# A change to a kernel

A Trainium2 kernel in raw Bass. Each change is traced through the code before it is run; then its result is given, and at the end why.

## The inputs

From the reference program:

~~~python
kernel_name = 'mk_lm_tower_d2_tok_ids256_r4_ddc9a3'
~~~

The reference program's inputs, by name, type and shape:

~~~text
x: int32 [32, 512]
L0_tok_token_W: float32 [128, 64]
L0_tok_pe: float32 [128, 64]
L0_attn_Wq: float32 [64, 64]
L0_attn_Wk: float32 [64, 64]
L0_ffn_route_id: int32 [64]
L0_ffn_Wi: float32 [128, 64]
L0_ffn_bi: float32 [128]
L0_ffn_Wr: float32 [2, 16, 128, 128]
L0_ffn_br: float32 [2, 16, 128]
L0_ffn_Ws: float32 [2, 1, 128, 128]
L0_ffn_bs: float32 [2, 1, 128]
L0_ffn_Wo: float32 [64, 128]
L0_ffn_bo: float32 [64]
L1_attn_Wq: float32 [64, 64]
L1_attn_bq: float32 [64]
L1_attn_Wk: float32 [64, 64]
L1_attn_bk: float32 [64]
L1_attn_Wv: float32 [64, 64]
L1_attn_bv: float32 [64]
L1_attn_Wo: float32 [64, 64]
L1_attn_bo: float32 [64]
L1_ffn_Wg: float32 [64, 8]
L1_ffn_bg: float32 [8]
L1_ffn_W1: float32 [8, 64, 128]
L1_ffn_b1: float32 [8, 128]
L1_ffn_W2: float32 [8, 128, 64]
L1_ffn_b2: float32 [8, 64]
~~~

## The kernel

This version passes the check below. Parts that the changes do not touch are left out, as marked.

~~~python
from contextlib import ExitStack
import numpy as np
import concourse.bass as bass
from concourse import mybir
F32 = mybir.dt.float32
F32R = mybir.dt.float32r
BF16 = mybir.dt.bfloat16
I32 = mybir.dt.int32
ALU = mybir.AluOpType
ACT = mybir.ActivationFunctionType
AX = mybir.AxisListType.X
P = 128
NSEQ, SEQ, D = 32, 512, 64
NT = SEQ // P
HID = 128
# ... lines 16 to 19 left out
EPS = 1e-5
LOAD = 4
# ... lines 22 to 25 left out
HIGHS, LOWS = 6, 5
# ... lines 27 to 29 left out
WROW = HID + 1
NONE, TAKEN = -3e38, 3e38
OFF = -(2.0 ** 100)
SPLIT = [("wq1", P), ("wk1", P), ("wi", HID), ("w1", NEXP1 * HID)]
HEAD = [("tok", D), ("pe", D), ("iota", 1), ("row", 1)]
PLAIN = [("wg", NEXP1), ("b2", D), ("w2", NEXP1 * D),
         ("sel", NEXP1 * HID), ("wq0", P), ("wk0", P), ("wv", P), ("wo1", D), ("bvc", P),
# ... lines 37 to 44 left out
class NormSignals:
    def __init__(self, sem, tag):
        self.xh_done = sem(f"{tag}_xh_done")
        self.sqsum_ready = sem(f"{tag}_sqsum_ready")
        self.sum_ready = sem(f"{tag}_sum_ready")
        self.xc_ready = sem(f"{tag}_xc_ready")
        self.sq_ready = sem(f"{tag}_sq_ready")
        self.var_ready = sem(f"{tag}_var_ready")
        self.xs_ready = sem(f"{tag}_xs_ready")
        self.xt_ready = sem(f"{tag}_xt_ready")
        self.x2_ready = sem(f"{tag}_x2_ready")
        self.h_done = sem(f"{tag}_h_done")
class AttentionSignals(NormSignals):
    def __init__(self, sem, tag):
        super().__init__(sem, tag)
        self.k2_ready = sem(f"{tag}_k2_ready")
        self.v_ready = sem(f"{tag}_v_ready")
# ... lines 62 to 78 left out
class RoutedSignals(NormSignals):
    def __init__(self, sem, tag):
# ... lines 81 to 83 left out
        self.h0_ready = sem(f"{tag}_h0_ready")
# ... lines 85 to 91 left out
class MixtureSignals(NormSignals):
    def __init__(self, sem, tag):
        super().__init__(sem, tag)
        self.xh_ready = sem(f"{tag}_xh_ready")
        self.g_ps = sem(f"{tag}_g_ps")
        self.mk_ready = sem(f"{tag}_mk_ready")
        self.b2_ps = sem(f"{tag}_b2_ps")
        self.mt_ps = sem(f"{tag}_mt_ps")
        self.m2_ready = sem(f"{tag}_m2_ready")
        self.u_ps = sem(f"{tag}_u_ps")
        self.gelu_ready = sem(f"{tag}_gelu_ready")
        self.high_ready = sem(f"{tag}_high_ready")
        self.low_dve = sem(f"{tag}_low_dve")
        self.low_pool = sem(f"{tag}_low_pool")
        self.down_ps = sem(f"{tag}_down_ps")
        self.h_half = sem(f"{tag}_h_half")
# ... lines 108 to 115 stand in the diff
        body(pair * 2 + 1, 1)
    for i in range(last, NSEQ):
        body(i, i % 2)
def known(i):
    return isinstance(i, int)
def has(i):
    return not known(i) or i < NSEQ
def tower_kernel(nc, tokens, route, pack, experts, out, ids_dram, pos_dram):
    at, width = columns()
    n_split = at[SPLIT[-1][0]][1]
    n_head = at[HEAD[-1][0]][1]
    with ExitStack() as ctx:
        def sb(name, shape, dt=F32):
            return ctx.enter_context(nc.sbuf_tensor(name, shape, dt))
        def ps(name):
            return ctx.enter_context(nc.psum_tensor(name, [P, 512], F32))
# ... lines 132 to 134 left out
        W = sb("W", [P, width])
        WH = sb("WH", [P, n_split], F32R)
        WL = sb("WL", [P, n_split], F32R)
        WR = sb("WR", [P, 2, NG, NLAY0 * WROW])
        WS = sb("WS", [P, NLAY0 * WROW])
        WC = sb("WC", [P, 2, NG, NLAY0 * WROW])
        AH = sb("AH", [P, P], F32R)
        AL = sb("AL", [P, P], F32R)
        VHL = sb("VHL", [P, 2 * D], F32R)
# ... lines 144 to 164 left out
        posb = sb("posb", [ROWS, 2, LOAD, SEQ], BF16)
        OH = sb("OH", [P, 2, SEQ], BF16)
        OP = sb("OP", [ROWS, 2, SEQ], BF16)
        stat = sb("stat", [P, 2, 4, NT])
        var = sb("var", [P, NT])
        XC = sb("XC", [P, 2, NT, D])
        SQ = sb("SQ", [P, NT, D])
        XN = sb("XN", [P, 2, NT, D])
        XS = sb("XS", [P, 2, NT, 2 * D], F32R)
# ... lines 174 to 179 left out
        PT = sb("PT", [P, 2, NT, SEQ])
# ... lines 181 to 183 left out
        OT = sb("OT", [P, 2, SEQ])
# ... lines 185 to 190 left out
        GL = sb("GL", [P, NEXP1, SEQ], F32R)
# ... lines 192 to 196 left out
        MK = sb("MK", [P, NT, P])
        bank = [ps(f"bank{k}") for k in range(8)]
        def w(name, rows=P):
            a, b = at[name]
            return W[0:rows, a:b]
# ... lines 202 to 209 left out
        def hb(i):
            return H[:, bass.ds(i, 1), :, :].rearrange("p a t d -> p (a t) d")
        def over(ap, n):
            return ap.unsqueeze(2).to_broadcast([P, NT, n])
        tok_in, head_in, pack_in, route_in = sem("tok_in"), sem("head_in"), sem("pack_in"), sem("route_in")
        high_set, low_set = sem("high_set"), sem("low_set")
        routed_in = [sem("routed_in0"), sem("routed_in1")]
        ids_out, pos_out, ids_in, pos_in, stored = sem("ids_out"), sem("pos_out"), [sem("ids_in0"), sem("ids_in1")], [sem("pos_in0"), sem("pos_in1")], sem("stored")
        dve_chain = sem("dve_chain")
        mean_done, sigma_done, xn_done = sem("mean_done"), sem("sigma_done"), sem("xn_done")
        consts_set, ids_ready, pos_ready, parts_ready, prod_ready, prod_read = (
            sem("consts_set"), sem("ids_ready"), sem("pos_ready"), sem("parts_ready"), sem("prod_ready"), sem("prod_read"))
        oh_ready, op_ready, emb_ready, h0_ready = sem("oh_ready"), sem("op_ready"), sem("emb_ready"), sem("h0_ready")
        a0, a1 = AttentionSignals(sem, "a0"), AttentionSignals(sem, "a1")
        f0, f1 = RoutedSignals(sem, "f0"), MixtureSignals(sem, "f1")
        block = ctx.enter_context(nc.Block())
        @block.sync
        def _(sp):
# ... lines 228 to 235 stand in the diff
            sp.wait_ge(pos_ready, 1)
            sp.dma_start(pos_dram.rearrange("s (p t) -> p s t", t=NT),
                         posn[:, :].rearrange("p (s t) -> p s t", t=NT)).then_inc(pos_out, 16)
            sp.wait_ge(ids_out, 16)
            sp.wait_ge(pos_out, 16)
            def load_ids(k, par):
                if k >= 2:
                    sp.wait_ge(op_ready, (k - 1) * LOAD)
                rows = slice(k * LOAD, (k + 1) * LOAD)
                sp.dma_start(idb[:, par, :, :],
# ... lines 246 to 252 stand in the diff
                if not known(i) or i >= 2:
                    sp.wait_ge(f0.wc_ready, i - 1)
                for g in range(NG):
                    expert = sp.value_load(route_sb[0:1, bass.ds(i * NG + g, 1)], min_val=0, max_val=NEXP0 - 1)
                    sp.dma_start(WR[:, par, g, :],
                                 experts[bass.ds(expert, 1), :, :].rearrange("a p n -> p (a n)"))\
                        .then_inc(routed_in[par], 16)
            sp.wait_ge(route_in, 16)
            sweep(sp, load_experts)
            out_rows = out.rearrange("b (p t) d -> p b (t d)", t=NT)
            def store(i, par):
                sp.wait_ge(f1.h_done, i + 1)
                sp.dma_start(out_rows[:, bass.ds(i, 1), :],
                             H[:, bass.ds(i, 1), :, :].rearrange("p a t d -> p a (t d)")).then_inc(stored, 16)
            sweep(sp, store)
            sp.wait_ge(stored, 16 * NSEQ)
        @block.gpsimd
        def _(pool):
            pl = nc.gpsimd
            pl.memset(half[:, :], -0.5).then_inc(consts_set, 1)
            pl.memset(ninv[:, :], -1.0 / D).then_inc(consts_set, 1)
            pl.memset(V1[:, :, :, :], 1.0).then_inc(consts_set, 1)
            pl.memset(f32(K2[:, :, :]), 1.0).then_inc(consts_set, 1)
# ... lines 276 to 314 stand in the diff
            lows = [(WL[:, 0:a], W[:, 0:a], WH[:, 0:a]),
                    (WL[0:D, a:b], W[0:D, a:b], WH[0:D, a:b]),
                    (W2[:, :, D:2 * D], w("w2").rearrange("p (e d) -> p e d", e=NEXP1), W2[:, :, 0:D]),
                    (B2[:, D:2 * D], w("b2"), B2[:, 0:D]),
# ... lines 319 to 343 stand in the diff
            sc_ = nc.scalar
            def embed(i, par):
# ... lines 346 to 351 stand in the diff
                     (WL[D:P, a:b], W[D:P, at["sel"][0]:at["sel"][1]]),
                     (W2[:, :, 0:D], w("w2").rearrange("p (e d) -> p e d", e=NEXP1)),
# ... lines 354 to 362 stand in the diff
                    act.wait_ge(s.st_ps, i * NT - 4)
                sc_.activation(X2[:, par, :], bank[0][:, :], ACT.Copy).then_inc(s.x2_ready, 1)
            def evac_o(s, src, rows, i, par):
                if s is f1:
                    act.wait_ge(s.down_ps, i * NEXP1 + NEXP1)
                else:
                    act.wait_ge(s.o_ps, i + 1)
                if not known(i) or i >= 2:
                    act.wait_ge(s.back_ps, i - 1)
                if s is f0:
                    ins = sc_.activation(OT[0:rows, par, :], src[0:rows, :], ACT.Identity, bias=w("bo0", D))
                else:
                    ins = sc_.activation(OT[0:rows, par, :], src[0:rows, :], ACT.Copy)
                ins.then_inc(s.ot_ready, 1)
            def attention(s, layer):
                def evac_q(i, par):
                    act.wait_ge(s.q_ps, i + 1)
                    if layer == 0:
                        sc_.activation(QH[:, par, :], bank[1][:, :], ACT.Copy).then_inc(s.qh_ready, 1)
                    else:
                        sc_.activation(QH[:, par, :], bank[1][:, :], ACT.Identity,
                                       bias=w("bq")).then_inc(s.qh_ready, 1)
                        act.wait_ge(s.k_ps, i + 1)
                        sc_.activation(KS[:, par, :], bank[3][:, :], ACT.Identity,
                                       bias=w("bk")).then_inc(s.kh_ready, 1)
                evac_x(s, 0, 0)
                evac_q(0, 0)
                evac_x(s, 1, 1)
                def body(i, par):
                    if not known(i) or i >= 1:
                        evac_o(s, bank[6], D + 1, i - 1, 1 - par)
                    act.wait_ge(s.m_ps, i + 1)
                    sc_.activation(Q2[D:D + 1, par, :], bank[7][D:D + 1, :], ACT.Copy).then_inc(s.m_ready, 1)
                    if has(i + 1):
                        evac_q(i + 1, 1 - par)
                    for kt in range(NT):
                        act.wait_ge(s.st_ps, i * NT + (kt + 1))
                        if kt == 0 and (not known(i) or i >= 2):
                            act.wait_ge(s.o_ps, i - 1)
                        sc_.activation(PT[:, par, kt, :], bank[4 + kt % 2][:, :], ACT.Exp,
                                       scale=SCALE).then_inc(s.e_ready, 1)
                    if has(i + 2):
                        evac_x(s, i + 2, par)
                sweep(act, body)
                evac_o(s, bank[6], D + 1, NSEQ - 1, 1)
            attention(a0, 0)
            act.wait_ge(a0.h_done, NSEQ)
            def ffn0_in(i, par):
                act.wait_ge(f0.wi_ps, i + 1)
                sc_.activation(F0[:, par, :], bank[1][:, :], ACT.Relu, bias=w("bi")).then_inc(f0.h0_ready, 1)
# ... lines 413 to 415 left out
            def ffn0(i, par):
                if has(i + 2):
                    evac_x(f0, i + 2, par)
                if has(i + 1):
# ... lines 420 to 430 left out
            sweep(act, ffn0)
            evac_o(f0, bank[4], D, NSEQ - 2, 0)
            evac_o(f0, bank[4], D, NSEQ - 1, 1)
            act.wait_ge(f0.h_done, NSEQ)
            attention(a1, 1)
            act.wait_ge(a1.h_done, NSEQ)
# ... lines 437 to 445 left out
            def gelu(i, e):
# ... lines 447 to 450 left out
                sc_.activation(G[:, e, :], bank[3 + e % 2][:, :], ACT.Gelu,
                               bias=W[:, at["b1"][0] + e:at["b1"][0] + e + 1]).then_inc(f1.gelu_ready, 1)
            def ffn1(i, par):
# ... lines 454 to 456 left out
                if has(i + 1):
# ... lines 458 to 462 left out
                if has(i + 2):
                    evac_x(f1, i + 2, par)
            sweep(act, ffn1)
            evac_o(f1, bank[6], P, NSEQ - 1, 1)
        @block.vector
        def _(dve):
            v = nc.vector
            count = [0]
            def link(ins):
                count[0] += 1
                ins.then_inc(dve_chain, 1)
                dve.wait_ge(dve_chain, count[0])
# ... lines 475 to 480 left out
            count[0] += 1
            dve.wait_ge(dve_chain, count[0])
# ... lines 483 to 487 left out
            link(v.tensor_tensor_scan(carry[:, :], pad[:, :], sep[:, :], 0.0, ALU.mult, ALU.max))
            link(v.tensor_tensor(skip[:, 1:], pad[:, 1:], carry[:, :-1], ALU.mult))
            link(v.tensor_scalar(kept[:, :], skip[:, :], -1.0, 1.0, ALU.mult, ALU.add))
            link(v.tensor_tensor_scan(run[:, :], inner[:, :], kept[:, :], 0.0, ALU.mult, ALU.add))
            link(v.scalar_tensor_tensor(pos[:, :], skip[:, :], -2.0 * NSEQ, run[:, :], ALU.mult, ALU.add))
            v.tensor_scalar(posn[:, :].rearrange("p (s t) -> p s t", t=NT), by_step(pos[:, :]), -1.0, None,
                            ALU.add).then_inc(pos_ready, 1)
# ... lines 495 to 497 left out
            tables = W[:, a:a + 2 * D].rearrange("p (a d) -> p a d", a=2)
            link(v.tensor_copy(T3[:, :, 0, :], tables))
            link(v.tensor_tensor(rest[:, :, :], tables, T3[:, :, 0, :], ALU.subtract))
            link(v.tensor_copy(T3[:, :, 1, :], rest[:, :, :]))
            link(v.tensor_tensor(T3[:, :, 2, :], rest[:, :, :], T3[:, :, 1, :], ALU.subtract))
            for k in range(PARTS):
                rows = slice(k * NSEQ, (k + 1) * NSEQ)
                v.tensor_copy(TP[rows, :], T3[rows, 1, k, :]).then_inc(parts_ready, 1)
            def one_hots(i, par):
                at_ = (i // LOAD) % 2, i % LOAD
                if i % LOAD == 0:
                    dve.wait_ge(ids_in[at_[0]], 16 * (i // (2 * LOAD) + 1))
                    dve.wait_ge(pos_in[at_[0]], 16 * (i // (2 * LOAD) + 1))
                if i >= 2:
                    dve.wait_ge(emb_ready, i - 1)
                v.tensor_scalar(OH[:, par, :].rearrange("k (t p) -> k t p", t=NT),
                                idb[:, at_[0], at_[1], :].rearrange("k (p t) -> k t p", t=NT),
                                w("iota"), None, ALU.is_equal).then_inc(oh_ready, 1)
# ... lines 516 to 521 stand in the diff
                v.tensor_copy(VHL[:, 0:D], bank[6][:, 0:D])
                v.tensor_copy(WS[:, :], w("ws"))
                link(v.tensor_copy(AH[:, :], bank[5][:, 0:P]))
                for l in range(NLAY0):
                    v.tensor_tensor(WS[:, l * WROW:l * WROW + HID], WS[:, l * WROW:l * WROW + HID],
                                    w("ident"), ALU.add)
                v.tensor_tensor(VHL[:, D:2 * D], bank[6][:, 0:D], f32(VHL[:, 0:D]), ALU.subtract)
# ... lines 529 to 551 stand in the diff
                dve.wait_ge(s.xs_ready, i + 1)
                dve.wait_ge(consts_set, CONSTS)
                v.tensor_copy(V1[:, par, :, 0:D], XN[:, par, :, :]).then_inc(s.v_ready, 1)
            def copy_k(s, keys, made, i, par):
                dve.wait_ge(made, i + 1)
                if not known(i) or i >= 2:
# ... lines 558 to 564 stand in the diff
                    if layer == 0:
                        v.tensor_tensor(Q2[0:D, par, :], bank[1][0:D, :], f32(QH[0:D, par, :]),
                                        ALU.subtract).then_inc(s.ql_ready, 1)
                        return
                    v.scalar_tensor_tensor(Q2[0:D, par, :], bank[1][0:D, :], w("bq", D), f32(QH[0:D, par, :]),
                                           ALU.add, ALU.subtract).then_inc(s.ql_ready, 1)
                    dve.wait_ge(s.kh_ready, i + 1)
                    a = at["bk"][0]
                    v.scalar_tensor_tensor(KS[D:P, par, :], bank[3][D:P, :], W[D:P, a:a + 1],
                                           f32(KS[D:P, par, :]), ALU.add, ALU.subtract).then_inc(s.kl_ready, 1)
                    dve.wait_ge(s.v_ps, i + 1)
                    o = bank[2][:, :].rearrange("p (t a d) -> p t a d", t=NT, a=2)
                    v.tensor_tensor(V1[:, par, :, 0:D], o[:, :, 0, :],
                                    VB[:, :].unsqueeze(1).to_broadcast([P, NT, D]), ALU.add).then_inc(s.vh_done, 1)
                    dve.wait_ge(s.vh_done, i + 1)
                    v.tensor_tensor(V1[:, par, :, 0:D], o[:, :, 1, :], V1[:, par, :, 0:D],
                                    ALU.add).then_inc(s.v_ready, 1)
                def maxima(i, par):
                    for t in range(NT):
                        dve.wait_ge(s.s_ps, i * NT + (t + 1))
                        v.tensor_reduce(nmax[:, par, t:t + 1], bank[2 + t % 2][:, :], axis=AX, op=ALU.max,
                                        negate=True).then_inc(s.max_ready, 1)
                def finish(i, par):
                    o = bank[7][:, :].rearrange("p (t d) -> p t d", t=NT)
                    dve.wait_ge(s.back_ps, i + 1)
                    c = base + i * 2
                    v.reciprocal(rec[:, :], o[:, :, D]).then_inc(dve_chain, 1)
                    dve.wait_ge(dve_chain, c + 1)
# ... lines 593 to 617 stand in the diff
                    if not known(i) or i >= 1:
                        finish(i - 1, 1 - par)
                    if has(i + 1):
                        maxima(i + 1, 1 - par)
# ... lines 622 to 628 stand in the diff
                if not known(i) or i >= 2:
                    dve.wait_ge(f0.l1_ps, i - 1)
                    dve.wait_ge(f0.h1_ready, i - 1)
                    dve.wait_ge(f0.h2_ready, i - 1)
                dve.wait_ge(routed_in[par], i * (8 * NG) + (16 - 8 * par) * NG)
                for g in range(NG):
                    ins = v.tensor_tensor(WC[:, par, g, :], WR[:, par, g, :], WS[:, :], ALU.add)
                ins.then_inc(f0.wc_ready, 1)
            def group(ap, g):
                return ap.rearrange("k (t g p) -> k g t p", t=NT, g=NG)[:, g, :, :]
            def layer1(i, par):
                dve.wait_ge(f0.l1_ps, i + 1)
                for g in range(NG):
                    ins = v.tensor_scalar(group(F2[:, par, :], g), group(bank[3][:, :], g),
                                          WC[:, par, g, WROW + HID:WROW + HID + 1], 0.0, ALU.add, ALU.max)
                ins.then_inc(f0.h2_ready, 1)
            def add_back(s, i):
                dve.wait_ge(s.back_ps, i + 1)
# ... lines 647 to 658 stand in the diff
                    layer1(i - 1, 1 - par)
                if has(i + 1):
                    experts_of(i + 1, 1 - par)
            sweep(dve, ffn0)
            add_back(f0, NSEQ - 3)
            layer1(NSEQ - 1, 1)
# ... lines 665 to 671 stand in the diff
            v.memset(g16[:, :, :], NONE).then_inc(dve_chain, 1)
            dve.wait_ge(dve_chain, link_base + 1)
            base1 = link_base + 1
            def gate_sum(i):
                c = base1 + i * GATE
                dve.wait_ge(f1.g_ps, i + 1)
                o = bank[1][:, 0:NT * 2 * NEXP1].rearrange("p (t a e) -> p t a e", t=NT, a=2)
                v.tensor_tensor(gs[:, :, :], o[:, :, 0, :],
                                w("bg").unsqueeze(1).to_broadcast([P, NT, NEXP1]), ALU.add).then_inc(dve_chain, 1)
                dve.wait_ge(dve_chain, c + 1)
                v.tensor_tensor(g16[:, :, 0:NEXP1], o[:, :, 1, :], gs[:, :, :], ALU.add).then_inc(dve_chain, 1)
            def gate_sort(i, meanwhile):
                dve.wait_ge(dve_chain, base1 + i * GATE + 2)
                meanwhile()
                for t in range(NT):
                    v.max(top[:, t, :], g16[:, t, 0:NEXP1]).then_inc(dve_chain, 1)
# ... lines 688 to 695 left out
            def gate_masks(i):
# ... lines 697 to 700 left out
                v.tensor_scalar(MK[:, :, D:D + NEXP1], took[:, :, 0:NEXP1], TAKEN / 2, -1.0,
                                ALU.is_lt, ALU.mult).then_inc(dve_chain, 1)
# ... lines 703 to 705 left out
                dve.wait_ge(f1.x2_ready, i + 1)
                if not known(i) or i >= 2:
                    dve.wait_ge(f1.b2_ps, i - 1)
                    dve.wait_ge(f1.u_ps, i * NEXP1 - NEXP1)
                v.tensor_copy(K2[0:D, par, :], f32(X2[0:D, par, :])).then_inc(f1.xh_ready, 1)
            def high(i, e):
                dve.wait_ge(f1.gelu_ready, i * NEXP1 + (e + 1))
                if not known(i) or i >= 1:
                    dve.wait_ge(f1.down_ps, i * NEXP1 + (e - 7))
                v.tensor_copy(GH[:, e, :], G[:, e, :]).then_inc(f1.high_ready, 1)
            def low(i, e):
                dve.wait_ge(f1.high_ready, i * NEXP1 + (e + 1))
                v.tensor_tensor(GL[:, e, :], G[:, e, :], f32(GH[:, e, :]), ALU.subtract).then_inc(f1.low_dve, 1)
            def add_halves(i):
                dve.wait_ge(f1.back_ps, i + 1)
                o = bank[7][:, :].rearrange("p (t d) -> p t d", t=NT)
# ... lines 722 to 728 stand in the diff
            gate_choose(0, lambda: None)
            gate_masks(0)
            def ffn1(i, par):
                if has(i + 4):
                    norm_sum(f1, i + 4, par)
                if not known(i) or i >= 2:
                    add_halves(i - 2)
                high(i, 0)
                if has(i + 1):
                    gate_sum(i + 1)
                low(i, 0)
                if has(i + 1):
                    gate_sort(i + 1, lambda: high(i, 1))
                else:
                    high(i, 1)
                if has(i + 1):
                    gate_choose(i + 1, lambda: high(i, 2))
                else:
                    high(i, 2)
                low(i, 2)
                if has(i + 1):
                    gate_masks(i + 1)
                high(i, 3)
                if has(i + 1):
                    copy_xh(i + 1, 1 - par)
                high(i, 4)
                if has(i + 3):
                    norm_squares(f1, i + 3, 1 - par)
                low(i, 4)
                high(i, 5)
                high(i, 6)
                low(i, 6)
                high(i, 7)
            sweep(dve, ffn1)
            add_halves(NSEQ - 2)
            add_halves(NSEQ - 1)
# ... lines 765 to 774 stand in the diff
                pe.wait_ge(oh_ready, i + 1)
                pe.wait_ge(op_ready, i + 1)
                if not known(i) or i >= 2:
                    pe.wait_ge(h0_ready, i - 1)
                for t in range(NT):
                    o = bank[par][:, t * D:(t + 1) * D]
                    cols = slice(t * P, (t + 1) * P)
                    for k in range(PARTS):
# ... lines 783 to 789 stand in the diff
                    last = nc.tensor.transpose(bank[0][:, t * P:(t + 1) * P], f32(XS[:, par, t, :]), w("ident"))
                last.then_inc(s.xt_ready, 1)
            def turn_back(s, i, par):
                pe.wait_ge(s.ot_ready, i + 1)
                if not known(i) or i >= 1:
                    pe.wait_ge(s.h_done, i)
                for t in range(NT):
                    last = nc.tensor.transpose(bank[7][:, t * P:(t + 1) * P], OT[:, par, t * P:(t + 1) * P],
                                               w("ident"))
                last.then_inc(s.back_ps, 1)
            def attention(s, layer):
                keys = X2 if layer == 0 else KS
                def project(i, par):
                    pe.wait_ge(s.x2_ready, i + 1)
                    if not known(i) or i >= 1:
                        pe.wait_ge(s.ql_ready, i)
                    hi, lo = (AH[:, :], AL[:, :]) if layer == 0 else (wh("wq1"), wl("wq1"))
                    mm(bank[1][:, :], hi, X2[:, par, :], start=True, stop=False)
                    mm(bank[1][:, :], lo, X2[:, par, :], start=False, stop=True).then_inc(s.q_ps, 1)
                    if layer == 0:
# ... lines 810 to 812 left out
                    mm(bank[3][:, :], wh("wk1"), X2[:, par, :], start=True, stop=False)
                    mm(bank[3][:, :], wl("wk1"), X2[:, par, :], start=False, stop=True).then_inc(s.k_ps, 1)
                    for t in range(NT):
                        last = mm(bank[2][:, t * P:(t + 1) * P], X2[:, par, t * P:(t + 1) * P], VHL[:, :],
                                  start=True, stop=True)
                    last.then_inc(s.v_ps, 1)
                def scores_for_max(i, par, t):
                    if t == 0:
                        pe.wait_ge(s.qh_ready, i + 1)
                        if layer == 1:
                            pe.wait_ge(s.kl_ready, i + 1)
                            pe.wait_ge(s.v_ready, i + 1)
                    if t >= 2:
                        pe.wait_ge(s.max_ready, i * NT + (t - 1))
                    elif not known(i) or i >= 1:
                        pe.wait_ge(s.max_ready, i * NT + (t - 1))
                    mm(bank[2 + t % 2][:, :], QH[:, par, t * P:(t + 1) * P], keys[:, par, :],
                       start=True, stop=True).then_inc(s.s_ps, 1)
                def spread_max(i, par):
# ... lines 832 to 834 left out
                    if not known(i) or i >= 2:
                        pe.wait_ge(s.h_done, i - 1)
                    for t in range(NT):
                        last = mm(bank[7][:, t * P:(t + 1) * P], nmax[:, par, t:t + 1].to_broadcast([P, P]),
                                  IR[:, :], start=True, stop=True)
                    last.then_inc(s.m_ps, 1)
                def scores(i, par, kt):
# ... lines 842 to 849 left out
                    mm(o, keys[:, par, cols], QH[:, par, :], start=True, stop=False)
                    mm(o, K2[0:D + 1, par, cols], Q2[0:D + 1, par, :], start=False, stop=True).then_inc(s.st_ps, 1)
                def values(i, par, kt):
                    pe.wait_ge(s.e_ready, i * NT + (kt + 1))
                    if kt == 0:
                        pe.wait_ge(s.v_ready, i + 1)
                        if not known(i) or i >= 1:
                            pe.wait_ge(s.ot_ready, i)
                    last = mm(bank[6][0:D + 1, :], V1[:, par, kt, :], PT[:, par, kt, :],
                              start=(kt == 0), stop=(kt == NT - 1))
                    if kt == NT - 1:
                        last.then_inc(s.o_ps, 1)
# ... lines 862 to 866 left out
                def body(i, par):
                    spread_max(i, par)
                    if has(i + 1):
                        project(i + 1, 1 - par)
                    if has(i + 2):
# ... lines 872 to 878 left out
                    if has(i + 1):
# ... lines 880 to 883 left out
                    if has(i + 1):
# ... lines 885 to 888 left out
                sweep(pe, body)
                turn_back(s, NSEQ - 1, 1)
            pe.wait_ge(prod_read, 1)
            pe.wait_ge(high_set, HIGHS)
            pe.wait_ge(low_set, LOWS)
            pe.wait_ge(h0_ready, NSEQ)
            attention(a0, 0)
            pe.wait_ge(a0.h_done, NSEQ)
            def group(ap, g):
                return ap.rearrange("k (t g p) -> k g t p", t=NT, g=NG)[:, g, :, :]
            def enter0(i, par):
                pe.wait_ge(f0.x2_ready, i + 1)
                if not known(i) or i >= 1:
                    pe.wait_ge(f0.h0_ready, i)
                mm(bank[1][:, :], wh("wi"), X2[:, par, :], start=True, stop=False)
                mm(bank[1][:, :], wl("wi"), X2[:, par, :], start=False, stop=True).then_inc(f0.wi_ps, 1)
            def routed(i, par, l):
                src, dst, done = (F0, bank[2], f0.l0_ps) if l == 0 else (F1, bank[3], f0.l1_ps)
                if l == 0:
                    pe.wait_ge(f0.wc_ready, i + 1)
                    pe.wait_ge(f0.h0_ready, i + 1)
# ... lines 910 to 915 left out
                for g in range(NG):
                    last = mm(group(dst[:, :], g), WC[:, par, g, l * WROW:l * WROW + HID],
                              group(src[:, par, :], g), start=True, stop=True)
                last.then_inc(done, 1)
            def leave0(i, par):
# ... lines 921 to 923 left out
                mm(bank[4][0:D, :], w("wo0"), F2[:, par, :], start=True, stop=True).then_inc(f0.o_ps, 1)
# ... lines 925 to 927 left out
            def ffn0(i, par):
                if has(i + 2):
                    pe.wait_ge(f0.x2_ready, i + 2)
                    turn(f0, i + 2, par)
                if has(i + 1):
# ... lines 933 to 940 left out
            sweep(pe, ffn0)
# ... lines 942 to 947 left out
            pe.wait_ge(f0.h_done, NSEQ)
            attention(a1, 1)
            pe.wait_ge(a1.h_done, NSEQ)
            def gate_scores(i, par):
# ... lines 952 to 954 left out
                for t in range(NT):
                    last = mm(bank[1][:, t * 2 * NEXP1:(t + 1) * 2 * NEXP1], X2[:, par, t * P:(t + 1) * P],
                              GHL[:, :], start=True, stop=True)
                last.then_inc(f1.g_ps, 1)
            def turn_masks(i, par):
# ... lines 960 to 962 left out
                for t in range(NT):
                    last = nc.tensor.transpose(bank[2][:, t * P:(t + 1) * P], MK[:, t, :], w("ident"))
                last.then_inc(f1.mt_ps, 1)
            def up(i, par, e):
# ... lines 967 to 971 left out
                elif not known(i) or i >= 1:
# ... lines 973 to 975 left out
                mm(o, WH[:, a:a + HID], X2[:, par, :], start=True, stop=False)
                mm(o, WL[0:D + 2 * NEXP1, a:a + HID], K2[0:D + 2 * NEXP1, par, :], start=False, stop=True)\
                    .then_inc(f1.u_ps, 1)
            def down_bias(i, par):
# ... lines 980 to 982 left out
                mm(bank[5 + par][:, :], B2[0:rows, :], K2[0:rows, par, :], start=True, stop=False)\
                    .then_inc(f1.b2_ps, 1)
            def down(i, par, e):
# ... lines 986 to 988 left out
                mm(o, W2[:, e, :], GH[:, e, :], start=False, stop=False)
                last = mm(o, W2[:, e, :], GL[:, e, :], start=False, stop=(e == NEXP1 - 1))
                last.then_inc(f1.down_ps, 1)
# ... lines 992 to 995 left out
            def ffn1(i, par):
                for e in range(NEXP1):
# ... lines 998 to 1005 left out
                    if e == 0 and has(i + 1):
                        gate_scores(i + 1, 1 - par)
                    if e == 5 and has(i + 1):
# ... lines 1009 to 1011 left out
                if has(i + 2):
                    pe.wait_ge(f1.x2_ready, i + 2)
                    turn(f1, i + 2, par)
            sweep(pe, ffn1)
# ... lines 1016 to 1018 left out
def kernel(**inputs):
# ... lines 1020 to 1023 left out
    pack = np.zeros((P, width), np.float32)
    def put(name, value, row=0):
# ... lines 1026 to 1029 left out
        pack[row:row + value.shape[0], a:a + value.shape[1]] = value
# ... lines 1031 to 1034 left out
    put("wq0", wide(x["L0_attn_Wq"]))
    put("wk0", wide(x["L0_attn_Wk"]))
# ... lines 1037 to 1040 left out
    put("wv", wide(x["L1_attn_Wv"]))
    put("wo1", x["L1_attn_Wo"].T)
    put("wo1", x["L1_attn_bo"][None, :], D)
    put("bvc", np.broadcast_to(x["L1_attn_bv"][:, None], (D, P)))
    put("bvc", np.ones((1, P), np.float32), D)
# ... lines 1046 to 1072 left out
    arrays = {
        "tokens": np.ascontiguousarray(x["x"]),
        "route": np.ascontiguousarray(x["L0_ffn_route_id"].reshape(1, -1)),
        "pack": pack,
# ... lines 1077 to 1086 left out
~~~

## The check

Each version is built for the chip and then run in the instruction-level simulator with its race detector on. The run must end, and the outputs must be finite and agree with the reference within bounds. A version can fail by a data race, a semaphore race, a deadlock, NaN or inf, wrong values, a read of memory that it has not written, or a refusal by the build. The simulator fills memory that was never written with NaN and refuses most reads of bytes that still belong to an earlier tile.

## Change 1, to the kernel above

~~~diff
--- before.py
+++ after.py
@@ -108,8 +108,8 @@
         self.o_ps = sem(f"{tag}_o_ps")
         self.ot_ready = sem(f"{tag}_ot_ready")
         self.back_ps = sem(f"{tag}_back_ps")
-def sweep(eng, body, first=4, last=NSEQ - 4):
-    for i in range(first):
+def sweep(eng, body, start=0, first=4, last=NSEQ - 4):
+    for i in range(start, first):
         body(i, i % 2)
     with eng.Fori(first // 2, last // 2) as pair:
         body(pair * 2, 0)
@@ -228,8 +228,6 @@
             sp.dma_start(tk[:, :].rearrange("p (s t) -> p s t", t=NT),
                          tokens.rearrange("s (p t) -> p s t", t=NT)).then_inc(tok_in, 16)
             sp.dma_start(W[:, n_split:n_head], pack[:, n_split:n_head]).then_inc(head_in, 16)
-            sp.dma_start(W[:, n_head:], pack[:, n_head:]).then_inc(pack_in, 16)
-            sp.dma_start(W[:, 0:n_split], pack[:, 0:n_split]).then_inc(pack_in, 16)
             sp.wait_ge(ids_ready, 1)
             sp.dma_start(ids_dram.rearrange("s (p t) -> p s t", t=NT),
                          idn[:, :].rearrange("p (s t) -> p s t", t=NT)).then_inc(ids_out, 16)
@@ -246,7 +244,11 @@
                              ids_dram[rows, :].unsqueeze(0).to_broadcast([P, LOAD, SEQ])).then_inc(ids_in[par], 16)
                 sp.dma_start(posb[:, par, :, :],
                              pos_dram[rows, :].unsqueeze(0).to_broadcast([ROWS, LOAD, SEQ])).then_inc(pos_in[par], 16)
-            for k in range(NSEQ // LOAD):
+            load_ids(0, 0)
+            load_ids(1, 1)
+            sp.dma_start(W[:, n_head:], pack[:, n_head:]).then_inc(pack_in, 16)
+            sp.dma_start(W[:, 0:n_split], pack[:, 0:n_split]).then_inc(pack_in, 16)
+            for k in range(2, NSEQ // LOAD):
                 load_ids(k, k % 2)
             sp.dma_start(route_sb[:, :], route).then_inc(route_in, 16)
             def load_experts(i, par):
@@ -276,39 +278,49 @@
             pl.memset(MK[:, :, :], 0.0).then_inc(consts_set, 1)
             pl.memset(OT[:, :, :], 0.0).then_inc(consts_set, 1)
             pool.wait_ge(consts_set, CONSTS)
-            def norm_centre(s, phase, i, par):
+            def norm_centre(s, before, phase, i, par):
                 pool.wait_ge(s.sum_ready, i + 1)
                 pl.tensor_tensor(stat[:, par, 1, :], stat[:, par, 0, :], ninv[:, :], ALU.mult).then_inc(mean_done, 1)
                 pool.wait_ge(mean_done, phase * NSEQ + i + 1)
                 if not known(i) or i >= 2:
                     pool.wait_ge(s.var_ready, i - 1)
+                elif before is not None:
+                    pool.wait_ge(before.var_ready, NSEQ - 1 + i)
                 pl.tensor_tensor(XC[:, par, :, :], hb(i), over(stat[:, par, 1, :], D), ALU.add)\
                     .then_inc(s.xc_ready, 1)
-            def norm_scale(s, phase, i, par):
+            def norm_scale(s, before, phase, i, par):
                 pool.wait_ge(s.var_ready, i + 1)
                 pl.tensor_tensor(stat[:, par, 3, :], stat[:, par, 2, :], half[:, :], ALU.pow).then_inc(sigma_done, 1)
                 pool.wait_ge(sigma_done, phase * NSEQ + i + 1)
+                if s is a0 and (not known(i) or i >= 2):
+                    pool.wait_ge(a0.v_ready, i - 1)
+                elif before is a0 and known(i) and i < 2:
+                    pool.wait_ge(a0.v_ready, NSEQ - 1 + i)
                 scale = over(stat[:, par, 3, :], D)
                 pl.tensor_tensor(XN[:, par, :, :], XC[:, par, :, :], scale, ALU.mult).then_inc(xn_done, 1)
                 if not known(i) or i >= 2:
                     pool.wait_ge(s.xt_ready, i - 1)
+                elif before is not None:
+                    pool.wait_ge(before.xt_ready, NSEQ - 1 + i)
                 pl.tensor_tensor(XS[:, par, :, 0:D], XC[:, par, :, :], scale, ALU.mult).then_inc(s.xh_done, 1)
                 pool.wait_ge(xn_done, phase * NSEQ + i + 1)
                 pool.wait_ge(s.xh_done, i + 1)
                 pl.tensor_tensor(XS[:, par, :, D:2 * D], XN[:, par, :, :], f32(XS[:, par, :, 0:D]),
                                  ALU.subtract).then_inc(s.xs_ready, 1)
-            def first_norms(s, phase):
-                norm_centre(s, phase, 0, 0)
-                for i in range(3):
-                    norm_centre(s, phase, i + 1, 1 - i % 2)
-                    norm_scale(s, phase, i, i % 2)
-            def norms(s, phase):
-                first_norms(s, phase)
+            def centre_on(s, before, after, phase, i, par):
+                if has(i):
+                    norm_centre(s, before, phase, i, par)
+                elif after is not None:
+                    norm_centre(after, s, phase + 1, i - NSEQ, par)
+            def scale_on(s, before, after, phase, i, par):
+                if has(i):
+                    norm_scale(s, before, phase, i, par)
+                elif after is not None:
+                    norm_scale(after, s, phase + 1, i - NSEQ, par)
+            def norms(s, before, after, phase):
                 def body(i, par):
-                    if has(i + 4):
-                        norm_centre(s, phase, i + 4, par)
-                    if has(i + 3):
-                        norm_scale(s, phase, i + 3, 1 - par)
+                    centre_on(s, before, after, phase, i + 4, par)
+                    scale_on(s, before, after, phase, i + 3, 1 - par)
                 sweep(pool, body)
             pool.wait_ge(high_set, HIGHS)
             a, b = at["w1"]
@@ -319,25 +331,23 @@
                     (GHL[:, NEXP1:2 * NEXP1], w("wg"), GHL[:, 0:NEXP1])]
             for low, full, high in lows:
                 pl.tensor_tensor(low, full, f32(high), ALU.subtract).then_inc(low_set, 1)
-            norms(a0, 0)
-            pool.wait_ge(a0.h_done, NSEQ)
-            norms(f0, 1)
-            pool.wait_ge(f0.h_done, NSEQ)
-            norms(a1, 2)
-            pool.wait_ge(a1.h_done, NSEQ)
-            first_norms(f1, 3)
+            norm_centre(a0, None, 0, 0, 0)
+            for i in range(3):
+                norm_centre(a0, None, 0, i + 1, 1 - i % 2)
+                norm_scale(a0, None, 0, i, i % 2)
+            norms(a0, None, f0, 0)
+            norms(f0, a0, a1, 1)
+            norms(a1, f0, f1, 2)
             def low(i, e):
                 pool.wait_ge(f1.high_ready, i * NEXP1 + (e + 1))
                 pl.tensor_tensor(GL[:, e, :], G[:, e, :], f32(GH[:, e, :]), ALU.subtract).then_inc(f1.low_pool, 1)
             def ffn1(i, par):
-                if has(i + 4):
-                    norm_centre(f1, 3, i + 4, par)
+                centre_on(f1, a1, None, 3, i + 4, par)
                 low(i, 1)
                 low(i, 3)
                 low(i, 5)
                 low(i, 7)
-                if has(i + 3):
-                    norm_scale(f1, 3, i + 3, 1 - par)
+                scale_on(f1, a1, None, 3, i + 3, 1 - par)
             sweep(pool, ffn1)
         @block.scalar
         def _(act):
@@ -346,6 +356,8 @@
                 act.wait_ge(emb_ready, i + 1)
                 sc_.activation(hb(i), bank[par][:, 0:NT * D].rearrange("p (t d) -> p t d", t=NT),
                                ACT.Copy).then_inc(h0_ready, 1)
+            for i in range(2 * LOAD):
+                embed(i, i % 2)
             act.wait_ge(pack_in, 32)
             a, b = at["w1"]
             highs = [(WH[:, :], W[:, 0:n_split]),
@@ -354,9 +366,10 @@
                      (B2[:, 0:D], w("b2")),
                      (GHL[:, 0:NEXP1], w("wg")),
                      (IR[:, :], w("ident"))]
-            for high, full in highs:
+            for k, (high, full) in enumerate(highs):
+                embed(2 * LOAD + k, k % 2)
                 sc_.activation(high, full, ACT.Copy).then_inc(high_set, 1)
-            sweep(act, embed)
+            sweep(act, embed, start=2 * LOAD + HIGHS, first=2 * LOAD + HIGHS)
             def evac_x(s, i, par):
                 act.wait_ge(s.xt_ready, i + 1)
                 if s is a0 and (not known(i) or i >= 2):
@@ -516,6 +529,22 @@
                 v.tensor_scalar(OP[:, par, :].rearrange("k (t p) -> k t p", t=NT),
                                 posb[:, at_[0], at_[1], :].rearrange("k (p t) -> k t p", t=NT),
                                 w("row", ROWS), None, ALU.is_equal).then_inc(op_ready, 1)
+            def norm_sum(s, i, par):
+                v.tensor_reduce(stat[:, par, 0, :], hb(i), axis=AX, op=ALU.add).then_inc(s.sum_ready, 1)
+            def norm_squares(s, i, par):
+                dve.wait_ge(s.xc_ready, i + 1)
+                v.tensor_tensor(SQ[:, :, :], XC[:, par, :, :], XC[:, par, :, :], ALU.mult).then_inc(s.sq_ready, 1)
+                dve.wait_ge(s.sq_ready, i + 1)
+                v.tensor_reduce(var[:, :], SQ[:, :, :], axis=AX, op=ALU.add).then_inc(s.sqsum_ready, 1)
+                dve.wait_ge(s.sqsum_ready, i + 1)
+                v.tensor_scalar(stat[:, par, 2, :], var[:, :], 1.0 / D, EPS, ALU.mult, ALU.add)\
+                    .then_inc(s.var_ready, 1)
+            def first_norms(s, i):
+                par = i % 2
+                dve.wait_ge(h0_ready, i + 1)
+                norm_sum(s, i, par)
+                if i >= 1:
+                    norm_squares(s, i - 1, 1 - par)
             def products():
                 dve.wait_ge(prod_ready, 1)
                 v.tensor_copy(VB[:, :], bank[7][:, 0:D])
@@ -529,23 +558,21 @@
                 v.tensor_tensor(AL[:, :], bank[5][:, 0:P], f32(AH[:, :]), ALU.subtract).then_inc(prod_read, 1)
             for i in range(NSEQ):
                 one_hots(i, i % 2)
-                if i == 2 * LOAD:
+                if i == 3 * LOAD:
                     products()
-            def norm_sum(s, i, par):
-                v.tensor_reduce(stat[:, par, 0, :], hb(i), axis=AX, op=ALU.add).then_inc(s.sum_ready, 1)
-            def norm_squares(s, i, par):
-                dve.wait_ge(s.xc_ready, i + 1)
-                v.tensor_tensor(SQ[:, :, :], XC[:, par, :, :], XC[:, par, :, :], ALU.mult).then_inc(s.sq_ready, 1)
-                dve.wait_ge(s.sq_ready, i + 1)
-                v.tensor_reduce(var[:, :], SQ[:, :, :], axis=AX, op=ALU.add).then_inc(s.sqsum_ready, 1)
-                dve.wait_ge(s.sqsum_ready, i + 1)
-                v.tensor_scalar(stat[:, par, 2, :], var[:, :], 1.0 / D, EPS, ALU.mult, ALU.add)\
-                    .then_inc(s.var_ready, 1)
-            def first_norms(s):
-                norm_sum(s, 0, 0)
-                for i in range(3):
-                    norm_sum(s, i + 1, 1 - i % 2)
-                    norm_squares(s, i, i % 2)
+                if i >= NSEQ - 4:
+                    first_norms(a0, i - (NSEQ - 4))
+            def sum_on(s, after, i, par):
+                if has(i):
+                    norm_sum(s, i, par)
+                elif after is not None:
+                    dve.wait_ge(s.h_done, i - NSEQ + 1)
+                    norm_sum(after, i - NSEQ, par)
+            def squares_on(s, after, i, par):
+                if has(i):
+                    norm_squares(s, i, par)
+                elif after is not None:
+                    norm_squares(after, i - NSEQ, par)
             def copy_v(s, i, par):
                 if not known(i) or i >= 2:
                     dve.wait_ge(s.o_ps, i - 1)
@@ -558,7 +585,7 @@
                     dve.wait_ge(s.st_ps, i * 4 - 4)
                 dve.wait_ge(consts_set, CONSTS)
                 v.tensor_copy(K2[0:D, par, :], f32(keys[0:D, par, :])).then_inc(s.k2_ready, 1)
-            def attention(s, base, layer):
+            def attention(s, after, base, layer):
                 keys, made = (X2, s.x2_ready) if layer == 0 else (KS, s.kh_ready)
                 def low_parts(i, par):
                     dve.wait_ge(s.qh_ready, i + 1)
@@ -593,25 +620,16 @@
                     v.tensor_tensor(ON[:, :, :], o[:, :, 0:D], over(rec[:, :], D), ALU.mult).then_inc(dve_chain, 1)
                     dve.wait_ge(dve_chain, c + 2)
                     v.tensor_tensor(hb(i), hb(i), ON[:, :, :], ALU.add).then_inc(s.h_done, 1)
-                norm_sum(s, 0, 0)
-                norm_sum(s, 1, 1)
-                norm_squares(s, 0, 0)
-                norm_sum(s, 2, 0)
-                norm_squares(s, 1, 1)
-                norm_sum(s, 3, 1)
-                low_parts(0, 0)
                 if layer == 0:
                     copy_v(s, 0, 0)
+                low_parts(0, 0)
                 copy_k(s, keys, made, 0, 0)
                 maxima(0, 0)
-                norm_squares(s, 2, 0)
                 def body(i, par):
-                    if has(i + 4):
-                        norm_sum(s, i + 4, par)
+                    sum_on(s, after, i + 4, par)
                     if layer == 0 and has(i + 1):
                         copy_v(s, i + 1, 1 - par)
-                    if has(i + 3):
-                        norm_squares(s, i + 3, 1 - par)
+                    squares_on(s, after, i + 3, 1 - par)
                     if has(i + 1):
                         low_parts(i + 1, 1 - par)
                         copy_k(s, keys, made, i + 1, 1 - par)
@@ -622,7 +640,7 @@
                 sweep(dve, body)
                 finish(NSEQ - 1, 1)
             dve.wait_ge(h0_ready, NSEQ)
-            attention(a0, count[0], 0)
+            attention(a0, f0, count[0], 0)
             dve.wait_ge(a0.h_done, NSEQ)
             base = count[0] + 2 * NSEQ
             def experts_of(i, par):
@@ -647,12 +665,9 @@
                 v.tensor_tensor(hb(i), hb(i), bank[7][:, :].rearrange("p (t d) -> p t d", t=NT)[:, :, 0:D],
                                 ALU.add).then_inc(s.h_done, 1)
             experts_of(0, 0)
-            first_norms(f0)
             def ffn0(i, par):
-                if has(i + 4):
-                    norm_sum(f0, i + 4, par)
-                if has(i + 3):
-                    norm_squares(f0, i + 3, 1 - par)
+                sum_on(f0, a1, i + 4, par)
+                squares_on(f0, a1, i + 3, 1 - par)
                 if not known(i) or i >= 3:
                     add_back(f0, i - 3)
                 if not known(i) or i >= 1:
@@ -665,7 +680,7 @@
             add_back(f0, NSEQ - 2)
             add_back(f0, NSEQ - 1)
             dve.wait_ge(f0.h_done, NSEQ)
-            attention(a1, base, 1)
+            attention(a1, f1, base, 1)
             dve.wait_ge(a1.h_done, NSEQ)
             GATE = 2 * NT + 4
             link_base = base + 2 * NSEQ
@@ -722,7 +737,6 @@
                 v.tensor_tensor(hb(i), hb(i), o[:, :, 0:D], ALU.add).then_inc(f1.h_half, 1)
                 dve.wait_ge(f1.h_half, i + 1)
                 v.tensor_tensor(hb(i), hb(i), o[:, :, D:2 * D], ALU.add).then_inc(f1.h_done, 1)
-            first_norms(f1)
             copy_xh(0, 0)
             gate_sum(0)
             gate_sort(0, lambda: None)
@@ -765,10 +779,6 @@
         @block.tensor
         def _(pe):
             mm = nc.tensor.matmul
-            pe.wait_ge(pack_in, 32)
-            mm(bank[5][:, 0:P], w("wq0", D), w("wk0", D), start=True, stop=True)
-            mm(bank[6][:, 0:D], w("wv", D), w("wo1", D), start=True, stop=True)
-            mm(bank[7][:, 0:D], w("bvc", D + 1), w("wo1", D + 1), start=True, stop=True).then_inc(prod_ready, 1)
             pe.wait_ge(parts_ready, PARTS)
             pe.wait_ge(consts_set, CONSTS)
             def embed(i, par):
@@ -783,7 +793,13 @@
                         mm(o, OH[:, par, cols], T3[:, 0, k, :], start=(k == 0), stop=False)
                     last = mm(o, OP[:, par, cols], TP[:, :], start=False, stop=True)
                 last.then_inc(emb_ready, 1)
-            sweep(pe, embed)
+            for i in range(2 * LOAD):
+                embed(i, i % 2)
+            pe.wait_ge(pack_in, 32)
+            mm(bank[5][:, 0:P], w("wq0", D), w("wk0", D), start=True, stop=True)
+            mm(bank[6][:, 0:D], w("wv", D), w("wo1", D), start=True, stop=True)
+            mm(bank[7][:, 0:D], w("bvc", D + 1), w("wo1", D + 1), start=True, stop=True).then_inc(prod_ready, 1)
+            sweep(pe, embed, start=2 * LOAD, first=2 * LOAD)
             def turn(s, i, par):
                 pe.wait_ge(s.xs_ready, i + 1)
                 for t in range(NT):
~~~

### Trace

**Step 1. The hunks.**
- `sweep` gains `start`.
- Sync: the two `pack_in` DMAs move behind `load_ids(0, 0)` and `load_ids(1, 1)`.
- Pool: the norms of a0, f0, a1 and f1 become one stream with `before`/`after`, and the `h_done` waits go. Touches stat, XC, XN, XS and new waits on var_ready, xt_ready and a0.v_ready.
- Scalar: embeds 0..7 run before `pack_in`, 8..13 between the six highs, the rest in the sweep. Banks 0 and 1.
- Vector: `first_norms(a0)` moves into the one-hot loop, products to i == 12, `sum_on`/`squares_on` cross phases, `copy_v(0)` precedes `low_parts(0)`.
- Tensor: the products (banks 5, 6, 7) move behind embed 7.

**Step 2. Loop counts.** On scalar, `range(8)` gives 0..7 and `embed(2 * LOAD + k, k % 2)` gives 8..13 with matching parity. `start=14, first=14` leaves an empty first range, then Fori(7, 14) covers 14..27 and the tail 28..31: 32 embeds. Tensor does 0..7, an empty range(8, 8), Fori(4, 14) for 8..27, and the tail: 32. Defaults still give 0..3, 4..27, 28..31.

**Step 3. Can the start-up hang?** Sync waits for `ids_ready`, `pos_ready`, `ids_out` and `pos_out` before the pack load. The printed early Vector work reads iota, row, tok and pe, all in HEAD, under `head_in`. The lines just before it are left out. Loads 0 and 1 have no `op_ready` wait, so the pack follows them at once; load 2 waits `op_ready` 4.

Tensor does embeds 0..7 from one-hots 0..7, then needs `pack_in` 32 and raises `prod_ready`. Vector reaches one_hots(12) needing `emb_ready` 11 and load 3, which needs `op_ready` 8. Embed 10 follows the products on Tensor without waiting on Vector's products. At i == 12 `products()` finds `prod_ready`. No cycle.

**Step 4. Who reads pack data early?** Vector's `products` reads ws and ident after `prod_ready`, which follows Tensor's `pack_in` wait. Scalar's highs follow its own wait, and pool's lows follow `high_set`. Both DMAs share one semaphore, but 32 is the full total, which is when the Trainium skill's DMA page says all data has landed. Banks 5..7 are disjoint from embed's banks 0 and 1, and attention still waits `prod_read`.

**Step 5. First norms inside the one-hot loop.** At i=28: `h0_ready` 1, sum 0. At 29: sum 1, then squares 0 needs `xc_ready` 1. Pool's centre 0 follows `high_set` 6 and the lows. The highs need embed 13, hence one_hots 13, long past. At 30: sum 2, squares 1 needs xc 2, and pool's centre 1 precedes scale 0. At 31: sum 3, squares 2 needs xc 3; centre 2 follows scale 0, which needs `var_ready` 1 from squares 0. It proceeds.

Pool then does scale 1, centre 3, and scale 2, which waits `a0.v_ready` 1 and `xt_ready` 1. `copy_v(0)` needs only `xs_ready` 1 and is now first in Vector's attention; turn 0 needs xs of 0. No hang.

Does sum 2 overwrite stat[0, 0] before pool reads it? Squares 0 waited `xc_ready` 1, after mean 0. stat[0, 2] for squares 2 follows xc 3, behind scale 0's `sigma_done` wait. H rows are ordered by `h0_ready`, and pool inherits that through `sum_ready`.

**Step 6. The a0 to f0 crossing, values.** Vector body 28: `sum_on(32)` waits `a0.h_done` 1 and sums row 0. Bodies 29, 30 and 31 sum rows 1, 2, 3 (h_done 2, 3, 4). Squares of f0 0, 1, 2 fall in bodies 29, 30, 31. f0's body 0 continues with sum 4 and squares 3, so nothing is doubled or lost. Parity holds since 32 is even. Pool: centres f0 0..3 in bodies 28..31, scales 0..2 in 29..31. `mean_done` goes 32 then 33, matching `(phase + 1) * NSEQ + 1`; `sigma_done` and `xn_done` agree.

**Step 7. Buffers at the crossing.**
- XC[0] for f0 0 replaces a0 30. Vector's squares 30 is closed by `before.var_ready` 31; pool's scale 30 ran in body 27 and ended on its `xn_done` and `xh_done` waits. For f0 1 the count is 32, scale 31 having run in body 28.
- XN[0] is read by `copy_v(30)`; `a0.v_ready` 31 closes that, and 32 the other slot. From f0 on, only pool reads XN in the printed code, since layer 1 fills V1 from bank 2.
- XS[0] is read by turn 30; `before.xt_ready` 31 closes it.
- stat[0, 0]: sum f0 0 in body 28 follows squares 30 in body 27, which waited `xc_ready` 31. stat[0, 2]: squares f0 0 waits f0.xc 1, issued behind scale 30.
- H row 0: pool reads it after f0 sum 1, hence after a0's h_done. Its next writer is f0's add-back, which follows Vector's xc wait.

**Step 8. Can the crossing hang?** Pool's scale f0 2 (body 31) waits `f0.xt_ready` 1, and Tensor turns f0 only after `a0.h_done` 32. Vector must finish a0 without it: squares f0 2 in body 31 needs f0.xc 3, from pool body 30, earlier. In pool's body 29, scale f0 0 needs `a0.v_ready` 31 (`copy_v(30)`, Vector body 29, ahead of squares f0 0 there) and `a0.xt_ready` 31. Scale f0 1 needs v_ready 32, from Vector body 30. f0's squares 3 needs xc 4, which pool issues in body 31 before the blocked scale. The chain resolves.

In the middle, say body 10, scale 13 waits `v_ready` 12, meaning `copy_v(11)`, issued in Vector body 10 before the squares 13 that scale needs anyway.

**Step 9. f0 to a1, and a1 to f1.** The same counts recur. In ffn0, body 28 waits f0.h_done 1, given by `add_back` 0 in body 3; body 31's 4 is given in body 6. Pool's last scale waits a1.xt 1, which needs f0.h_done 32, and Vector's body 31 depends only on the earlier centre. In a1, Vector's start loses its sums, and squares 3 in body 0 finds centre a1 3 issued. For f1, ffn1 calls `norm_sum(f1, i + 4)` from 4 and squares from 3, matching pool's `centre_on(f1, a1, None, 3, ...)`. Pool's lows still wait `high_ready`.

**Step 10. Chain counts.** `first_norms` does not use `link`, and `count[0]` is taken after the loop, so moving products leaves `base` right. SQ and var remain Vector-only, with waits between write and read. New operands are legal: pool touches SBUF only.

**Step 11. Weighing.** No fault was found. The riskiest access is pool's write of XN for f0 0 while a0 still runs; `pool.wait_ge(a0.v_ready, NSEQ - 1 + i)` closes it. The riskiest ordering is scale f0 2 against the end of a0, resolved by the centre issued first. Left-out Vector and Tensor lines carry some residual risk. The forecast is a pass.

Verdict before the run: it passes the check (chance of passing: 88 in 100).

### Result

The version passed the check.

## Why change 1 passed

A near version failed with a data race:

~~~text
RaceCondition: Single-core race (core 0)
WRITE(XN) without proper synchronization with prior op READ(XN) which is DVE instruction #107, but this WRITE is only synchronized with DVE instructions through #106.
Prior Instruction I-2530 : DVE TensorCopy wait:S[consts_set]>=6 out=[dt.float32@V1_set:[[520, 128], [65, 4], [1, 64]]] in=[dt.float32@XN_set:[[512, 128], [1, 256]]]  update:S[a0_v_ready]++1
Current Instruction I-517 :  PL TensorTensor wait:S[sigma_done]>=3 out=[dt.float32@XN_set:[[512, 128], [1, 256]]] in=[dt.float32@XC_set:[[512, 128], [1, 256]], dt.float32@stat_set+12:[[32, 128], [1, 4], [0, 64]]] op=AluOpType.mult  update:S[xn_done]++1
~~~

From that version to this one:

~~~diff
--- before.py
+++ after.py
@@ -293,4 +293,8 @@
                 pl.tensor_tensor(stat[:, par, 3, :], stat[:, par, 2, :], half[:, :], ALU.pow).then_inc(sigma_done, 1)
                 pool.wait_ge(sigma_done, phase * NSEQ + i + 1)
+                if s is a0 and (not known(i) or i >= 2):
+                    pool.wait_ge(a0.v_ready, i - 1)
+                elif before is a0 and known(i) and i < 2:
+                    pool.wait_ge(a0.v_ready, NSEQ - 1 + i)
                 scale = over(stat[:, par, 3, :], D)
                 pl.tensor_tensor(XN[:, par, :, :], XC[:, par, :, :], scale, ALU.mult).then_inc(xn_done, 1)
~~~

The easiest place to break is Pool's write of `XN[:, par, :, :]` for a0's sequence 2, which reuses the slot that `copy_v(0)` reads.

Before the change, `copy_v(s, 0, 0)` stood ahead of `norm_squares(s, 2, 0)` in Vector's attention. Pool's `pool.wait_ge(s.var_ready, i + 1)` for i = 2 therefore also covered that read. The change moves squares 2 into the one-hot loop at i = 31, ahead of `copy_v(0)`, so `var_ready` 3 no longer implies it.

The near version shows the loss. I-517, waiting `sigma_done` 3 (phase 0, i = 2), writes XN at offset 0. It is ordered only through DVE #106, while the read, I-2530, which raises `a0_v_ready`, is #107. That numbering fits `copy_v(0)` coming directly after squares 2.

In this version `pool.wait_ge(a0.v_ready, i - 1)` asks for 1 at i = 2, which is exactly that copy. The deciding rule comes from the message: the write must be synchronized with the prior read on the other engine.

From sequence 3 on, and at the f0 crossing, `copy_v(s, i + 1, 1 - par)` still precedes `squares_on(s, after, i + 3, 1 - par)`, so there the added waits repeat an existing order. A run with only the `elif` removed: not run.

On a chip. No chip run of this version is shown, and a pass in the simulator leaves that open.

The trace in hindsight. The forecast was right. 

Step 5 decided the start-up but quoted the `a0.v_ready` 1 wait for scale 2 only as a possible hang. It never asked which read of XN that wait protects. Step 11 placed the risk at f0 0, where `copy_v(30)` already precedes squares f0 0 in Vector body 29, as step 8 itself records. The wait that mattered was the one at a0 sequence 2.

Step 3's remark on `head_in` rested on left-out lines. The pass settles, for the simulator, the hang doubts of steps 3, 5 and 8.

To carry over. When a producer step is hoisted ahead of a consumer on the same engine, check each cross-engine wait on that producer's semaphore: it may have been the only thing ordering the consumer's read before the slot's next write, first at the earliest reuse.
